# A change to a kernel

A Trainium2 kernel in Tile. Each change is traced through the code before it is run; then its result is given, and at the end why.

## The inputs

From the reference program:

~~~python
kernel_name = 'mk_gnn_resnorm_d1_gnn_128_55a191'
def setup_inputs(seed: int = 0):
    np.random.seed(seed)
    _w = jnp.asarray
    def _rec_inputs():
        import jax
        import jax.numpy as jnp
        _gk = jax.random.key(seed)
        x = -1.785e-05 + 0.08841 * jax.random.normal(jax.random.fold_in(_gk, 1), (50000, 128), jnp.float32)
        _s = jax.random.randint(jax.random.fold_in(_gk, 2), (400000,), 0, 50000, jnp.int32)
        _d = jax.random.randint(jax.random.fold_in(_gk, 3), (400000,), 0, 50000, jnp.int32)
        _loop = jnp.arange(50000, dtype=jnp.int32)
        src = jnp.concatenate([_s, _d, _loop])
        dst = jnp.concatenate([_d, _s, _loop])
        _o = jnp.argsort(dst, stable=True)
        src = src[_o]
        dst = dst[_o]
        edge_type_16 = jax.random.randint(jax.random.fold_in(_gk, 12), (850000,), 0, 16, jnp.int32)
        return x, src, dst, edge_type_16
    x, src, dst, edge_type_16 = _rec_inputs()
    def _L0_gnn_setup():
        import jax, jax.numpy as jnp
        import numpy as np
        N_ENT = 50000
        N_REL = 16
        N_BASES = 8
        H_DIM = 128
        N_EDGES = 800000
        def _rgcn_layer(h, src, dst, rel, basis, w_comp, loop_w, bias):
            W = jnp.einsum('rb,bio->rio', w_comp, basis)
            seg = dst.astype(jnp.int32) * N_REL + rel.astype(jnp.int32)
            agg = jax.ops.segment_sum(h[src], seg, num_segments=N_ENT * N_REL)
            agg = agg.reshape(N_ENT, N_REL, -1)
            msg = jnp.einsum('nri,rio->no', agg, W)
            out = msg + h @ loop_w + bias
            return jax.nn.relu(out)
        key = jax.random.key(seed)
        ks = jax.random.split(key, 12)
        s = 1.0 / np.sqrt(H_DIM)
        inp = {'entity_emb': jax.random.normal(ks[0], (N_ENT, H_DIM), jnp.float32) * s, 'basis1': jax.random.normal(ks[1], (N_BASES, H_DIM, H_DIM), jnp.float32) * s, 'w_comp1': jax.random.normal(ks[2], (N_REL, N_BASES), jnp.float32) * (1.0 / np.sqrt(N_BASES)), 'loop_w1': jax.random.normal(ks[3], (H_DIM, H_DIM), jnp.float32) * s, 'bias1': jnp.zeros((H_DIM,), jnp.float32), 'basis2': jax.random.normal(ks[4], (N_BASES, H_DIM, H_DIM), jnp.float32) * s, 'w_comp2': jax.random.normal(ks[5], (N_REL, N_BASES), jnp.float32) * (1.0 / np.sqrt(N_BASES)), 'loop_w2': jax.random.normal(ks[6], (H_DIM, H_DIM), jnp.float32) * s, 'bias2': jnp.zeros((H_DIM,), jnp.float32), 'src': jax.random.randint(ks[7], (N_EDGES,), 0, N_ENT, jnp.int32), 'dst': jax.random.randint(ks[8], (N_EDGES,), 0, N_ENT, jnp.int32), 'rel_type': jax.random.randint(ks[9], (N_EDGES,), 0, N_REL, jnp.int32)}
        return inp
    _L0_gnn_all = _L0_gnn_setup()
    _L0_gnn_in = {k: v for k, v in _L0_gnn_all.items() if k in ('basis1', 'w_comp1', 'loop_w1', 'bias1', 'basis2', 'w_comp2', 'loop_w2', 'bias2', )}
    del _L0_gnn_all
    return {
        "x": x,
        "src": src,
        "dst": dst,
        "edge_type_16": edge_type_16,
        "L0_gnn_basis1": _L0_gnn_in["basis1"],
        "L0_gnn_w_comp1": _L0_gnn_in["w_comp1"],
        "L0_gnn_loop_w1": _L0_gnn_in["loop_w1"],
        "L0_gnn_bias1": _L0_gnn_in["bias1"],
        "L0_gnn_basis2": _L0_gnn_in["basis2"],
        "L0_gnn_w_comp2": _L0_gnn_in["w_comp2"],
        "L0_gnn_loop_w2": _L0_gnn_in["loop_w2"],
        "L0_gnn_bias2": _L0_gnn_in["bias2"],
    }
~~~

## The kernel

This version passes the check below. Parts that the changes do not touch are left out, as marked.

~~~python
from contextlib import ExitStack
import concourse.bass as bass
import concourse.tile as tile
from concourse import mybir
from concourse._compat import with_exitstack
from concourse.bass import ds
F32 = mybir.dt.float32
# ... lines 8 to 13 stand in the diff
PSUM = bass.MemoryType.PSUM
DRAM = bass.MemoryType.DRAM
P = 128
EPR = 850000
ROW = 10
# ... lines 19 to 27 stand in the diff
def divisor(n, most):
    return max(d for d in range(1, most + 1) if n % d == 0)
@with_exitstack
def tile_rgcn_resnorm(
    ctx: ExitStack,
    tc: tile.TileContext,
    x: bass.AP,
    edges: bass.AP,
    row_last: bass.AP,
    basis1: bass.AP,
    w_comp1: bass.AP,
    loop_w1: bass.AP,
    bias1: bass.AP,
    basis2: bass.AP,
    w_comp2: bass.AP,
    loop_w2: bass.AP,
    bias2: bass.AP,
    out: bass.AP,
):
    nc = tc.nc
# ... lines 48 to 61 stand in the diff
    nc.gpsimd.iota(col, pattern=[[1, P]], base=0, channel_multiplier=0, allow_small_or_imprecise_dtypes=True)
    part = consts.tile([P, 1], F32, name="part")
# ... lines 64 to 70 stand in the diff
    steps = consts.tile([P, AT - 1], F32, name="steps")
    nc.gpsimd.iota(
        steps, pattern=[[NR, AT - 1]], base=NR, channel_multiplier=0, allow_small_or_imprecise_dtypes=True
    )
    passed = consts.tile([P, AT - 1], F32, name="passed")
    nc.vector.tensor_scalar(passed, steps, part, None, op0=OP.is_le)
    its_tile = consts.tile([P, 1], F32, name="its_tile")
    nc.vector.tensor_reduce(its_tile, passed, AX.X, OP.add)
    its_rel = consts.tile([P, 1], F32, name="its_rel")
    nc.vector.scalar_tensor_tensor(its_rel, its_tile, float(-NR), part, op0=OP.mult, op1=OP.add)
    one_tile = consts.tile([P, AT], F32, name="one_tile")
    nc.vector.tensor_scalar(one_tile, col[:, :AT], its_tile, None, op0=OP.is_equal)
    eps = consts.tile([P, 1], F32, name="eps")
    nc.vector.memset(eps, EPS)
    COMP, BASIS, LOOP, BIAS, EACH = [], [], [], [], []
    for n, (basis, w_comp, loop_w, bias) in enumerate(
        ((basis1, w_comp1, loop_w1, bias1), (basis2, w_comp2, loop_w2, bias2))
    ):
        bs = consts.tile([P, NB, D], F32, name=f"basis{n}")
        nc.scalar.dma_start(bs, basis.rearrange("b i o -> i b o"))
        BASIS.append(bs)
        wc = consts.tile([P, NR, NB], F32, name=f"comp{n}")
        nc.scalar.dma_start(
            wc, bass.AP(tensor=w_comp.tensor, offset=w_comp.offset, ap=[[0, P], [NB, NR], [1, NB]])
        )
        COMP.append(wc)
        lw = consts.tile([P, D], F32, name=f"loop{n}")
        nc.scalar.dma_start(lw, loop_w)
        LOOP.append(lw)
        b = consts.tile([P, D], F32, name=f"bias{n}")
        nc.scalar.dma_start(b, bass.AP(tensor=bias.tensor, offset=bias.offset, ap=[[0, P], [1, D]]))
        BIAS.append(b)
        ec = consts.tile([P, NB], F32, name=f"ec{n}")
        nc.scalar.dma_start(
            ec, bass.AP(tensor=w_comp.tensor, offset=w_comp.offset, ap=[[0, AT], [NB, NR], [1, NB]])
        )
        each = consts.tile([P, AT, NB], F32, name=f"each{n}")
        nc.vector.tensor_tensor(
            each,
            ec[:, None, :].to_broadcast([P, AT, NB]),
            one_tile[:, :, None].to_broadcast([P, AT, NB]),
            op=OP.mult,
        )
        EACH.append(each)
# ... lines 115 to 121 stand in the diff
        )
    def turned(h, m, sb):
        tp = ps_o.tile([P, D], F32, name="po")
        nc.tensor.transpose(tp[:, :m], h, ident[:m, :m])
        hT = sb.tile([P, P], F32, name="hT")
        nc.scalar.copy(hT[:, :m], tp[:, :m])
        return hT[:, :m]
# ... lines 129 to 266 stand in the diff
        mv = sb.tile([P, 2], F32, name="mv")
        nc.vector.bn_aggr(mv[:m], st[:m])
        sd = sb.tile([P, 1], F32, name="sd")
        nc.scalar.activation(sd[:m], mv[:m, 1:2], AF.Sqrt, bias=eps[:m])
        rs = sb.tile([P, 1], F32, name="rs")
        nc.vector.reciprocal(rs[:m], sd[:m])
        nm = sb.tile([P, 1], F32, name="nm")
        nc.vector.scalar_tensor_tensor(nm[:m], mv[:m, 0:1], -1.0, rs[:m], op0=OP.mult, op1=OP.mult)
        o = sb.tile([P, D], F32, name="o")
# ... lines 276 to 284 stand in the diff
                    engines=[mybir.EngineType.SP],
                    min_val=0,
                    max_val=N - P,
# ... lines 288 to 319 stand in the diff
                    nc.tensor.matmul(
                        ps[: k * WN], aT[:, b, : k * WN], BASIS[n][:, b, :], start=b == 0, stop=b == NB - 1
                    )
# ... lines 323 to 329 stand in the diff
                )
                pn = ps_n.tile([P, D], F32, name="pn")
                nc.tensor.matmul(pn, own[: k * WN], st[: k * WN], start=True, stop=not c)
                if c:
# ... lines 334 to 343 stand in the diff
                return kept, pn
            def ended(n, a, n0, xw):
                if n == 0:
                    h = sb.tile([P, D], F32, name="h")
                    nc.scalar.activation(h, a, AF.Relu)
                    nc.sync.dma_start(H1[ds(n0, P), :], h)
                else:
# ... lines 351 to 364 stand in the diff
                    xw = None
                    if n:
# ... lines 367 to 377 stand in the diff
                        grid[:, None, :WN].to_broadcast([P, ks, WN]),
                        key[:, c * K : c * K + ks, None].to_broadcast([P, ks, WN]),
                        op=OP.is_equal,
                    )
                    hot = hp.tile([P, K, NB, WN], F32, name="hot")
                    nc.vector.tensor_tensor(
                        hot[:, :ks],
                        pm[:, t0 : t0 + ks, :, None].to_broadcast([P, ks, NB, WN]),
                        own[:, :ks, None, :].to_broadcast([P, ks, NB, WN]),
                        op=OP.mult,
                    )
                    aT = hp.tile([P, NB, S], F32, name="aT")
                    for k in range(0, ks, PER):
                        m = min(PER, ks - k)
                        pa = ps_a.tile([P, BANK], F32, name="pa")
                        for i in range(m):
                            nc.tensor.matmul(
                                pa[:, i * NB * WN : (i + 1) * NB * WN],
                                g[:, k + i, :],
                                hot[:, k + i].rearrange("e b w -> e (b w)"),
                                start=True,
                                stop=True,
                            )
                        nc.scalar.copy(
                            aT[:, :, k * WN : (k + m) * WN].rearrange("d b (i w) -> d i b w", w=WN),
                            pa[:, : m * NB * WN].rearrange("d (i b w) -> d i b w", i=m, w=WN),
                        )
                        if k == 0 and late is not None:
                            kept = finish(kept, *late)
# ... lines 407 to 413 stand in the diff
        L2 = dram.tile([N, D], F32, name="L2")
        with tc.tile_pool(name="io", bufs=2) as io, tc.tile_pool(name="sbf", bufs=2) as sb:
            before = io.tile([P, P], F32, name="before", bufs=1)
            nc.vector.tensor_scalar(before, col, part, None, op0=OP.is_lt)
            def components(rl, p, n):
                hot = sb.tile([P, ROW, NR], F32, name="hot")
                nc.vector.tensor_tensor(
                    hot[:p],
                    col[:p, None, :NR].to_broadcast([p, ROW, NR]),
                    rl[:, :, None].to_broadcast([p, ROW, NR]),
                    op=OP.is_equal,
                )
                each = sb.tile([P, ROW, NB, NR], F32, name="each", bufs=1)
                nc.vector.tensor_tensor(
                    each[:p],
                    hot[:p, :, None, :].to_broadcast([p, ROW, NB, NR]),
                    COMP[n].rearrange("p r b -> p b r")[:p, None, :, :].to_broadcast([p, ROW, NB, NR]),
                    op=OP.mult,
                )
                comp = sb.tile([P, ROW, NB], F32, name="comp")
                nc.vector.tensor_reduce(comp[:p], each[:p], AX.X, OP.add)
                return comp[:p]
            def load(of, n0, k, m, name):
                t = io.tile([P, U, D], F32, name=name)
                nc.sync.dma_start(t[:m, :k, :], of[ds(n0, k * m), :].rearrange("(j p) d -> p j d", p=m))
                return t
            def looped(h, n, L, m, n0):
                op = ps_n.tile([P, D], F32, name="pn")
                nc.tensor.matmul(op[:m], turned(h, m, sb), LOOP[n], start=True, stop=True)
                s = sb.tile([P, D], F32, name="sl")
                nc.vector.tensor_add(s[:m], op[:m], BIAS[n][:m])
                nc.sync.dma_start(L[ds(n0, m), :], s[:m])
            def hidden_looped(s, xt, m, n0):
                t = sb.tile([P, D], F32, name="tf")
                nc.scalar.activation(t[:m], s, AF.Relu)
                nc.sync.dma_start(H1[ds(n0, m), :], t[:m])
                looped(t[:m], 1, L2, m, n0)
            def norm(s, xt, m, n0):
                t = sb.tile([P, D], F32, name="tf")
                nc.vector.scalar_tensor_tensor(t[:m], s, 0.0, xt, op0=OP.max, op1=OP.add)
                nc.sync.dma_start(out[ds(n0, m), :], normed(t[:m], m, sb)[:m])
            def nodes(of, then, also=None):
# ... lines 456 to 464 left out
            def added(h, n, L):
                def block(r0, p):
                    raw = io.tile([P, 3, ROW], I32, name="raw_f")
# ... lines 468 to 474 left out
                    to = io.tile([P, ROW], I32, name="to_f")
# ... lines 476 to 479 left out
                    for e in range(ROW):
# ... lines 481 to 484 left out
                        for b in range(NB):
                            if b % (BANK // D) == 0:
                                mb = ps_a.tile([P, BANK], F32, name="pa")
# ... lines 488 to 494 left out
                            of = mb[:p, b % (BANK // D) * D : (b % (BANK // D) + 1) * D]
                            by = comp[:, e, b : b + 1]
                            if b == 0:
                                nc.vector.tensor_scalar(msg[:p], of, by, None, op0=OP.mult)
                            else:
                                nc.vector.scalar_tensor_tensor(msg[:p], of, by, msg[:p], op0=OP.mult, op1=OP.add)
                        at = tf[:p, e : e + 1]
                        tp = ps_o.tile([P, D], F32, name="po")
                        nc.tensor.transpose(tp[:p, :p], at.to_broadcast([p, p]), ident[:p, :p])
                        same = sb.tile([P, P], F32, name="same")
                        nc.vector.tensor_scalar(same[:p, :p], tp[:p, :p], at, None, op0=OP.is_equal)
                        scr = sb.tile([P, P], F32, name="scr_f")
                        nb = sb.tile([P, 1], F32, name="nb")
                        nc.vector.scalar_tensor_tensor(
                            scr[:p, :p], same[:p, :p], 1.0, before[:p, :p], op0=OP.mult, op1=OP.mult, accum_out=nb[:p]
                        )
                        late = sb.tile([P, 1], F32, name="late")
                        nc.vector.tensor_scalar(late[:p], nb[:p], 0.0, float(N), op0=OP.is_gt, op1=OP.mult)
                        write = sb.tile([P, 1], I32, name="write")
                        nc.vector.tensor_add(write[:p], late[:p], at)
                        op = ps_n.tile([P, D], F32, name="pn")
                        nc.tensor.matmul(op[:p], same[:p, :p], msg[:p], start=True, stop=True)
                        old = sb.tile([P, D], F32, name="old")
                        gather(old[:p], L, to[:p, e : e + 1])
                        new = sb.tile([P, D], F32, name="new")
                        nc.vector.tensor_add(new[:p], op[:p], old[:p])
                        nc.gpsimd.indirect_dma_start(
                            out=L,
                            out_offset=bass.IndirectOffsetOnAxis(ap=write[:p, 0:1], axis=0),
                            in_=new[:p],
                            in_offset=None,
                            bounds_check=N - 1,
                            oob_is_err=False,
                        )
                with tc.For_i(0, E // ROW // P, 1) as i:
                    block(i * P, P)
                if E // ROW % P:
                    block(E // ROW // P * P, E // ROW % P)
            nodes(x, lambda h, xt, m, n0: looped(h, 0, L1, m, n0))
            added(x, 0, L1)
# ... lines 535 to 544 stand in the diff
    import concourse.bacc as _bacc
    nc = _bacc.Bacc("TRN2", target_bir_lowering=False, num_devices=1)
    args = [
        nc.dram_tensor(name, a.shape, mybir.dt.from_np(a.dtype), kind="ExternalInput").ap()
        for name, a in arrays.items()
    ]
    args.append(nc.dram_tensor("out_0_dram", arrays["in_x_dram"].shape, F32, kind="ExternalOutput").ap())
    with tile.TileContext(nc) as tc:
        tile_rgcn_resnorm(tc, *args)
    return nc
def laid_out(inputs):
    import numpy as np
    src, dst, rel = (np.asarray(inputs[k]).reshape(-1, EPR) for k in ("src", "dst", "edge_type_16"))
    arrays = {
        "x": np.asarray(inputs["x"]),
        "edges": np.concatenate([src, dst, rel], axis=1),
# ... lines 561 to 563 left out
def kernel(**inputs):
    from concourse.bass_utils import run_bass_kernel_spmd as _run
# ... lines 566 to 569 left out
~~~

## The check

Each version is built for the chip and then run in the instruction-level simulator with its race detector on. The run must end, and the outputs must be finite and agree with the reference within bounds. A version can fail by a data race, a semaphore race, a deadlock, NaN or inf, wrong values, a read of memory that it has not written, or a refusal by the build. The simulator fills memory that was never written with NaN and refuses most reads of bytes that still belong to an earlier tile. Tile gives a tile its slot at its first write; tiles of one tag take their slots in the order in which the code first writes them, while other ready work may be reordered; a deadlock over slots is found when the kernel is built.

## Change 1, to the kernel above

~~~diff
--- before.py
+++ after.py
@@ -8,6 +8,7 @@
 I32 = mybir.dt.int32
 BF16 = mybir.dt.bfloat16
 U8 = mybir.dt.uint8
+U16 = mybir.dt.uint16
 AF = mybir.ActivationFunctionType
 OP = mybir.AluOpType
 AX = mybir.AxisListType
@@ -19,9 +20,13 @@
 WN = 12
 K = P // WN
 S = K * WN
-BATCH = 8
+RUN = 672
+HALF = K // 2
+LIVE = HALF * P
+BITS = 6
 AT = 8
 PER = 5
+Q = AT // 2
 GATHERS = 6
 EPS = 1e-5
 BANK = 512
@@ -48,14 +53,17 @@
     N, D = x.shape
     NR, NB = w_comp1.shape
     E = edges.shape[1] // 3
-    n_tiles = -(-E // P)
-    C = -(-n_tiles // K)
-    assert D == P and N >= P and edges.shape[0] == 1 and AT * NR == P and PER * NB * WN <= BANK and AT * PER * NB <= BANK and K == 2 * PER and C >= 2 and E % ROW == 0
+    R = -(-E // RUN)
+    C = -(-R // 2)
+    NG, NL = -(-R // P), -(-C // P)
+    assert D == P and N >= P and edges.shape[0] == 1 and AT * NR == P and PER * NB * WN <= BANK and AT * PER * NB <= BANK and PER == HALF and S <= P and C >= 3 and N <= 1 << 16 and E % ROW == 0
     full, rest = divmod(N, P)
     U = divisor(full, 15)
     assert E < 1 << 24 and 2 * N < 1 << 24
     dram = ctx.enter_context(tc.tile_pool(name="dram", bufs=1, space=DRAM))
     H1 = dram.tile([N, D], F32, name="H1")
+    REL = dram.tile([NG * P, LIVE], U8, name="REL")
+    LREL = dram.tile([NL * P, P], U8, name="LREL")
     consts = ctx.enter_context(tc.tile_pool(name="consts", bufs=1))
     ps_c = ctx.enter_context(tc.tile_pool(name="ps_c", bufs=1, space=PSUM))
     col = consts.tile([P, P], F32, name="col")
@@ -64,7 +72,7 @@
     nc.gpsimd.iota(part, pattern=[[0, 1]], base=0, channel_multiplier=1, allow_small_or_imprecise_dtypes=True)
     ident = consts.tile([P, P], F32, name="ident")
     nc.vector.tensor_scalar(ident, col, part, None, op0=OP.is_equal)
-    fixed = ps_c.tile([P, 2, P], F32, name="fixed")
+    fixed = ps_c.tile([P, BANK // P, P], F32, name="fixed")
     grid, apart = fixed[:, 0, :], fixed[:, 1, :]
     nc.vector.tensor_copy(grid, col)
     nc.vector.tensor_scalar(apart, col, -1.0, part, op0=OP.mult, op1=OP.add)
@@ -115,7 +123,8 @@
     ps_a = ctx.enter_context(tc.tile_pool(name="ps_a", bufs=2, space=PSUM))
     ps_o = ctx.enter_context(tc.tile_pool(name="ps_o", bufs=1, space=PSUM))
     ps_n = ctx.enter_context(tc.tile_pool(name="ps_n", bufs=1, space=PSUM))
-    ps_m = ctx.enter_context(tc.tile_pool(name="ps_m", bufs=2, space=PSUM))
+    ps_m = ctx.enter_context(tc.tile_pool(name="ps_m", bufs=1, space=PSUM))
+    ps_h = ctx.enter_context(tc.tile_pool(name="ps_h", bufs=1, space=PSUM))
     def gather(to, of, idx):
         nc.gpsimd.indirect_dma_start(
             out=to, out_offset=None, in_=of, in_offset=bass.IndirectOffsetOnAxis(ap=idx, axis=0)
@@ -129,138 +138,277 @@
     def column(j, first, ap):
         return bass.AP(tensor=edges.tensor, offset=edges.offset + j * E + first, ap=ap)
     rows = [consts.tile([P, K, D], F32, name=f"g{i}") for i in range(GATHERS)]
-    n_first = 0
-    n_batches = -(-n_tiles // (P * BATCH))
-    src = consts.tile([P, n_batches * P * BATCH], I32, name="src")
-    key = consts.tile([P, n_batches * P * BATCH], F32, name="key")
+    src = consts.tile([P, NG * P * HALF], I32, name="src")
+    key = consts.tile([P, NG * P * HALF], BF16, name="key")
     base_i = consts.tile([1, C], I32, name="base_i")
     dist = consts.tile([P, C], F32, name="dist")
-    slot = consts.tile([P, C], F32, name="slot")
-    good = consts.tile([1, 1], I32, name="good")
-    with tc.tile_pool(name="meta1", bufs=1) as m1, tc.tile_pool(name="meta", bufs=2) as mp:
-        ones = m1.tile([P, P], F32, name="ones")
-        nc.vector.memset(ones, 1.0)
-        def looked_at(i):
-            raw = mp.tile([P, 2, BATCH, P], I32, name="raw")
-            e0 = i * P * BATCH * P
-            whole, part_of = divmod(min(E - e0, P * BATCH * P), BATCH * P)
-            flat = raw.rearrange("p j b e -> p j (b e)")
-            if whole < P:
-                nc.vector.memset(flat[:, 0, :], 0)
-                nc.vector.memset(flat[:, 1, :], N)
-            for j in range(2):
-                if whole:
-                    nc.sync.dma_start(flat[:whole, j, :], column(j, e0, [[BATCH * P, whole], [1, BATCH * P]]))
-                if part_of:
-                    nc.sync.dma_start(
-                        flat[whole : whole + 1, j, :part_of],
-                        column(j, e0 + whole * BATCH * P, [[part_of, 1], [1, part_of]]),
-                    )
-            return raw
-        raw = looked_at(0)
-        first_i = m1.tile([K, C], I32, name="first_i")
-        nc.vector.memset(first_i, N)
-        with nc.allow_non_contiguous_dma(reason="one word in P"):
-            nc.scalar.dma_start(first_i[:, : n_tiles // K], column(1, 0, [[P, K], [K * P, n_tiles // K], [1, 1]]))
-            if n_tiles % K:
-                nc.scalar.dma_start(
-                    first_i[: n_tiles % K, C - 1 :],
-                    column(1, (C - 1) * K * P, [[P, n_tiles % K], [1, 1], [1, 1]]),
-                )
-        picked = m1.tile([P, n_batches + 2], F32, name="picked")
-        nc.vector.memset(picked, 0.0)
-        for i in range(n_batches):
-            if i:
-                raw = looked_at(i)
-            tb = mp.tile([P, BATCH], F32, name="tb")
-            nc.vector.tensor_scalar(tb, raw[:, 1, :, 0], float(N - WN), None, op0=OP.min)
-            rel0 = mp.tile([P, BATCH, P], F32, name="rel0")
-            nc.vector.tensor_tensor(rel0, raw[:, 1], tb[:, :, None].to_broadcast([P, BATCH, P]), op=OP.subtract)
-            srcf = mp.tile([P, BATCH, P], F32, name="srcf")
-            nc.scalar.copy(srcf, raw[:, 0])
-            t0 = i * P * BATCH
-            for of, to in ((srcf, src), (rel0, key)):
-                at = to[:, t0 : t0 + P * BATCH].rearrange("e (p b) -> e b p", b=BATCH)
-                for b0 in range(0, BATCH, BANK // P):
-                    tp = ps_a.tile([P, BANK], F32, name="pa")
-                    for b in range(BANK // P):
-                        nc.tensor.transpose(tp[:, b * P : (b + 1) * P], of[:, b0 + b, :], ident)
-                    nc.scalar.copy(at[:, b0 : b0 + BANK // P, :], tp.rearrange("e (b p) -> e b p", p=P))
-            while n_first < min(GATHERS, C - 1) and (n_first + 1) * K <= (i + 1) * P * BATCH:
-                for k in range(K):
-                    gather(rows[n_first][:, k, :], x, src[:, n_first * K + k : n_first * K + k + 1])
-                n_first += 1
-            own = mp.tile([P, BATCH, P], F32, name="own")
-            nc.vector.tensor_scalar(own, rel0, 0.0, None, op0=OP.is_ge)
-            nc.vector.scalar_tensor_tensor(
-                own.rearrange("p b e -> p (b e)"),
-                rel0.rearrange("p b e -> p (b e)"),
-                float(WN),
-                own.rearrange("p b e -> p (b e)"),
-                op0=OP.is_lt,
-                op1=OP.mult,
-                accum_out=picked[:, i : i + 1],
+    slot = consts.tile([P, NG * P // 2], F32, name="slot")
+    before_first = consts.tile([P, 2], F32, name="before_first")
+    bad = consts.tile([1, 1], I32, name="bad")
+    squares = consts.tile([P, NG], F32, name="squares")
+    picked = consts.tile([P, 3 * NG + 3], F32, name="picked")
+    ones = consts.tile([P, 2 * RUN], F32, name="ones")
+    place = consts.tile([P, 2 * RUN], F32, name="place")
+    place64 = consts.tile([P, LIVE], F32, name="place64")
+    bit = fixed[:, 2:, :].rearrange("p a b -> p (a b)").bitcast(U8)
+    spread = [consts.tile([HALF, S], F32, name=f"spread{h}") for h in range(2)]
+    within = consts.tile([P, 1], F32, name="within")
+    nc.vector.memset(ones, 1.0)
+    nc.gpsimd.iota(place, pattern=[[1, 2 * RUN]], base=0, channel_multiplier=0, allow_small_or_imprecise_dtypes=True)
+    nc.gpsimd.iota(place64, pattern=[[64, LIVE]], base=0, channel_multiplier=0, allow_small_or_imprecise_dtypes=True)
+    nc.vector.memset(squares, 0.0)
+    nc.vector.memset(picked, 0.0)
+    def set_up(pool):
+        for h in range(2):
+            nc.gpsimd.iota(
+                spread[h],
+                pattern=[[1, S]],
+                base=-h * HALF * WN,
+                channel_multiplier=-WN,
+                allow_small_or_imprecise_dtypes=True,
             )
-        tile_base = m1.tile([K, C], F32, name="tile_base")
-        nc.vector.tensor_scalar(tile_base, first_i, float(N - WN), None, op0=OP.min)
-        base1 = m1.tile([1, C], F32, name="base1")
-        nc.vector.tensor_scalar(base1, tile_base[0:1], float(N - P), None, op0=OP.min)
-        nc.vector.memset(base1[:, 0:1], 0.0)
-        nc.vector.memset(base1[:, C - 1 :], float(N - P))
+            ahead = pool.tile([HALF, S], F32, name="ahead")
+            nc.vector.tensor_scalar(ahead, spread[h], 0.0, None, op0=OP.is_ge)
+            nc.vector.scalar_tensor_tensor(spread[h], spread[h], float(WN), ahead, op0=OP.is_lt, op1=OP.mult)
+        later = pool.tile([HALF, 1], F32, name="later")
+        nc.vector.tensor_scalar(later, part[:HALF], float(HALF), None, op0=OP.add)
+        po = ps_o.tile([P, D], F32, name="po")
+        nc.tensor.matmul(po[:S, :1], spread[0], part[:HALF], start=True, stop=False)
+        nc.tensor.matmul(po[:S, :1], spread[1], later, start=False, stop=True)
+        nc.vector.scalar_tensor_tensor(within[:S], po[:S, :1], float(-WN), part[:S], op0=OP.mult, op1=OP.add)
+        yield
+        first = pool.tile([1, C], I32, name="first")
+        with nc.allow_non_contiguous_dma(reason="one word in two runs"):
+            nc.sync.dma_start(first, column(1, 0, [[1, 1], [2 * RUN, C], [1, 1]]))
+        base1 = pool.tile([1, C], F32, name="base1")
+        nc.vector.tensor_scalar(base1, first, float(N - P), None, op0=OP.min)
         nc.vector.tensor_copy(base_i, base1)
-        spread = m1.tile([K, S], F32, name="spread")
-        nc.gpsimd.iota(
-            spread, pattern=[[1, S]], base=0, channel_multiplier=-WN, allow_small_or_imprecise_dtypes=True
-        )
-        ahead = m1.tile([K, S], F32, name="ahead")
-        nc.vector.tensor_scalar(ahead, spread, 0.0, None, op0=OP.is_ge)
-        nc.vector.scalar_tensor_tensor(spread, spread, float(WN), ahead, op0=OP.is_lt, op1=OP.mult)
-        base = m1.tile([P, C], F32, name="base")
-        within = m1.tile([P, 1], F32, name="within")
+        off = pool.tile([1, C], F32, name="off")
+        nc.vector.memset(off[:, C - 1 :], 0.0)
+        nc.vector.tensor_tensor(off[:, : C - 1], base1[:, 1:], base1[:, : C - 1], op=OP.subtract)
+        yield
+        for c0 in range(0, C, D):
+            k = min(D, C - c0)
+            po = ps_o.tile([P, D], F32, name="po")
+            nc.tensor.matmul(po[:, :k], ones[0:1, :P], off[:, c0 : c0 + k], start=True, stop=True)
+            nc.vector.tensor_copy(dist[:, c0 : c0 + k], po[:, :k])
+        yield
+        nc.vector.memset(off, float(N - 1))
+        nc.vector.tensor_copy(off[:, : C - 1], first[:, 1:])
+        nc.vector.tensor_tensor(off, off, base1, op=OP.subtract)
+        nc.vector.scalar_tensor_tensor(
+            off, off, float(P - 1), ones[0:1, :C], op0=OP.is_le, op1=OP.mult, accum_out=picked[0:1, 3 * NG : 3 * NG + 1]
+        )
+        nc.vector.tensor_tensor(off, base1, first, op=OP.subtract)
         po = ps_o.tile([P, D], F32, name="po")
-        nc.tensor.matmul(po[:S, :1], spread, part[:K, :], start=True, stop=True)
+        nc.tensor.matmul(po[:, :2], ones[0:1, :P], off[:, C - 2 :], start=True, stop=True)
+        nc.vector.tensor_copy(before_first, po[:, :2])
         nc.vector.scalar_tensor_tensor(
-            within[:S], po[:S, :1], float(-WN), part[:S], op0=OP.mult, op1=OP.add
-        )
-        for c0 in range(0, C, D):
-            cs = slice(c0, min(c0 + D, C))
-            k = cs.stop - c0
-            po = ps_o.tile([P, D], F32, name="po")
-            nc.tensor.matmul(po[:, :k], ones[0:1, :], base1[:, cs], start=True, stop=True)
-            nc.vector.tensor_copy(base[:, cs], po[:, :k])
-            po = ps_o.tile([P, D], F32, name="po")
-            nc.tensor.matmul(po[:S, :k], spread, tile_base[:, cs], start=True, stop=True)
-            nc.vector.scalar_tensor_tensor(
-                slot[:S, cs], po[:S, :k], within[:S], base[:S, cs], op0=OP.add, op1=OP.subtract
+            off[:, : C - 2],
+            off[:, : C - 2],
+            0.0,
+            ones[0:1, : C - 2],
+            op0=OP.is_equal,
+            op1=OP.mult,
+            accum_out=picked[0:1, 3 * NG + 1 : 3 * NG + 2],
+        )
+        nc.vector.tensor_scalar(picked[0:1, 3 * NG + 2 :], first[:, 0:1], 0.0, None, op0=OP.is_equal)
+        yield
+    def read(j, to, first, step, length):
+        whole = max(0, min(P, (E - length - first) // step + 1))
+        at = j * E + first
+        if whole:
+            nc.sync.dma_start(
+                to[:whole], bass.AP(tensor=edges.tensor, offset=edges.offset + at, ap=[[step, whole], [1, length]])
             )
-        nc.vector.memset(dist[:, C - 1 :], 0.0)
-        nc.vector.tensor_tensor(dist[:, : C - 1], base[:, 1:], base[:, : C - 1], op=OP.subtract)
-        near = m1.tile([P, C], F32, name="near")
-        nc.vector.tensor_scalar(near[0:1], dist[0:1], 0.0, None, op0=OP.is_ge)
+        left = min(E - first - whole * step, length)
+        if whole < P and left > 0:
+            nc.sync.dma_start(
+                to[whole : whole + 1, :left],
+                bass.AP(tensor=edges.tensor, offset=edges.offset + at + whole * step, ap=[[left, 1], [1, left]]),
+            )
+    def closed_up(word, of_bit, last, bits, wanted=None):
+        for b in range(bits):
+            step = 1 << b
+            end = last - step
+            if wanted is not None:
+                end = min(end, wanted + (1 << bits) - (2 << b))
+            of, value = of_bit(b)
+            for a in range(0, end, RUN):
+                k = min(RUN, end - a)
+                nc.vector.tensor_scalar(bit[:, :k], of[:, a + step : a + step + k], value, None, op0=OP.bitwise_and)
+                nc.vector.copy_predicated(word[:, a : a + k], bit[:, :k], word[:, a + step : a + step + k])
+            yield
+    def runs(g, pool):
+        r0 = g * P
+        m = min(P, R - r0)
+        s_i = pool.tile([P, RUN], I32, name="s_i")
+        d_i = pool.tile([P, RUN + 1], I32, name="d_i")
+        r_i = pool.tile([P, RUN], I32, name="r_i")
+        ends = r0 * RUN + P * RUN + 1 > E
+        if ends:
+            nc.vector.memset(s_i, 0)
+            nc.vector.memset(d_i, N)
+            nc.vector.memset(r_i, 0)
+        read(1, d_i, r0 * RUN, RUN, RUN + 1)
+        read(0, s_i, r0 * RUN, RUN, RUN)
+        read(2, r_i, r0 * RUN, RUN, RUN)
+        word = pool.tile([P, RUN], I32, name="word")
+        halves = word.bitcast(U16).rearrange("p (e h) -> p e h", h=2)
+        quarters = word.bitcast(U8).rearrange("p (e q) -> p e q", q=4)
+        first = pool.tile([P, 1], F32, name="run_first")
+        nc.vector.tensor_scalar(first, d_i[:, 0:1], -1.0, None, op0=OP.mult)
+        k_f = pool.tile([P, RUN], F32, name="k_f")
+        nc.scalar.activation(k_f, d_i[:, :RUN], AF.Identity, bias=first)
+        nc.scalar.copy(halves[:, :, 0], s_i)
+        nc.scalar.copy(quarters[:, :, 3], r_i)
+        loop = pool.tile([P, RUN], F32, name="loop_f")
+        nc.vector.tensor_tensor(loop, d_i[:, 1:], d_i[:, :RUN], op=OP.subtract)
+        nc.vector.scalar_tensor_tensor(quarters[:, :, 2], loop, 0.0, k_f, op0=OP.is_equal, op1=OP.mult)
+        loops = pool.tile([P, 1], F32, name="loops")
+        nc.vector.tensor_tensor(loops, d_i[:, RUN:], d_i[:, 0:1], op=OP.subtract)
+        taken = pool.tile([P, 1], F32, name="taken")
+        if ends:
+            nc.vector.tensor_scalar(taken, part, float(m - 1), float(RUN), op0=OP.is_lt, op1=OP.mult)
+            some = pool.tile([P, 1], F32, name="some")
+            nc.vector.tensor_scalar(
+                some, part, float(m - 1), float(min(RUN, E - (r0 + m - 1) * RUN)), op0=OP.is_equal, op1=OP.mult
+            )
+            nc.vector.tensor_add(taken, taken, some)
+            nc.vector.tensor_tensor(taken, taken, loops, op=OP.subtract)
+        else:
+            nc.vector.tensor_scalar(taken, loops, -1.0, float(RUN), op0=OP.mult, op1=OP.add)
+        nc.vector.tensor_scalar(taken, taken, 64.0, -64.0, op0=OP.mult, op1=OP.add)
+        yield
+        yield from closed_up(word, lambda b: (quarters[:, :, 2], 1 << b), RUN, BITS)
+        srcf = pool.tile([P, LIVE], F32, name="srcf")
+        nc.scalar.copy(srcf, halves[:, :LIVE, 0])
+        t0 = r0 * HALF
+        def put(of, to):
+            at = to[:, t0 : t0 + P * HALF].rearrange("e (r k) -> e k r", k=HALF)
+            for k0 in range(0, HALF, BANK // P):
+                m = min(BANK // P, HALF - k0)
+                tp = ps_a.tile([P, BANK], F32, name="pa")
+                for k in range(m):
+                    nc.tensor.transpose(tp[:, k * P : (k + 1) * P], of[:, (k0 + k) * P : (k0 + k + 1) * P], ident)
+                nc.scalar.copy(at[:, k0 : k0 + m, :], tp[:, : m * P].rearrange("e (k r) -> e k r", r=P))
+        put(srcf, src)
+        begin = pool.tile([P, HALF], F32, name="begin")
+        tiles = quarters[:, :LIVE, 2].rearrange("p (k e) -> p k e", e=P)
+        nc.vector.tensor_copy(begin, tiles[:, :, 0])
+        keyf = pool.tile([P, LIVE], F32, name="keyf")
+        nc.vector.tensor_tensor(
+            keyf.rearrange("p (k e) -> p k e", e=P),
+            tiles,
+            begin[:, :, None].to_broadcast([P, HALF, P]),
+            op=OP.subtract,
+        )
+        nc.vector.scalar_tensor_tensor(keyf, place64, taken, keyf, op0=OP.subtract, op1=OP.max)
+        put(keyf, key)
+        rel8 = pool.tile([P, LIVE], U8, name="rel8")
+        nc.scalar.copy(rel8, quarters[:, :LIVE, 3])
+        nc.sync.dma_start(REL[r0 : r0 + P], rel8)
+        yield
+        low = pool.tile([P, 1], I32, name="low")
+        nc.vector.memset(low, N)
+        with nc.allow_non_contiguous_dma(reason="one word in two runs"):
+            if m // 2:
+                nc.sync.dma_start(low[: m // 2 * 2], column(1, r0 * RUN, [[2 * RUN, m // 2], [0, 2], [1, 1]]))
+            if m % 2:
+                nc.sync.dma_start(low[m - 1 : m], column(1, (r0 + m - 1) * RUN, [[1, 1], [1, 1]]))
+        least = pool.tile([P, 1], F32, name="least")
+        nc.vector.tensor_scalar(least, low, float(N - P), None, op0=OP.min)
+        nc.vector.tensor_tensor(least, d_i[:, 0:1], least, op=OP.subtract)
+        nc.vector.tensor_scalar(begin, begin, least, None, op0=OP.add)
+        po = ps_o.tile([P, D], F32, name="po")
+        nc.tensor.transpose(po[:HALF, :], begin, ident)
+        offs = pool.tile([HALF, P], F32, name="offs")
+        nc.scalar.copy(offs, po[:HALF, :])
+        po = ps_o.tile([P, D], F32, name="po")
+        for h in range(2):
+            nc.tensor.matmul(
+                po[:S, : P // 2],
+                spread[h],
+                offs.rearrange("k (c h) -> k c h", h=2)[:, :, h],
+                start=h == 0,
+                stop=h == 1,
+            )
+        nc.vector.tensor_scalar(
+            slot[:S, g * P // 2 : (g + 1) * P // 2], po[:S, : P // 2], within[:S], None, op0=OP.add
+        )
+        yield
+        scr = pool.tile([P, RUN], F32, name="scr")
         nc.vector.scalar_tensor_tensor(
-            near[0:1],
-            dist[0:1],
-            float(P),
-            near[0:1],
+            scr, loop, 1.0, loop, op0=OP.mult, op1=OP.mult, accum_out=squares[:, g : g + 1]
+        )
+        yield
+        nc.vector.tensor_tensor(scr, s_i, d_i[:, :RUN], op=OP.is_equal)
+        yield
+        nc.vector.scalar_tensor_tensor(
+            scr, loop, 1.0, scr, op0=OP.is_equal, op1=OP.mult, accum_out=picked[:, 3 * g : 3 * g + 1]
+        )
+        yield
+        nc.vector.scalar_tensor_tensor(
+            scr[:, :LIVE],
+            keyf,
+            float(WN - 1),
+            ones[:, :LIVE],
             op0=OP.is_le,
             op1=OP.mult,
-            accum_out=picked[0:1, n_batches : n_batches + 1],
-        )
-        nc.vector.tensor_scalar(near[:S], slot[:S], 0.0, None, op0=OP.is_ge)
+            accum_out=picked[:, 3 * g + 1 : 3 * g + 2],
+        )
+        nc.vector.tensor_scalar(
+            picked[:, 3 * g + 2 : 3 * g + 3], loops, float((1 << BITS) - 1), None, op0=OP.is_le
+        )
+        yield
+    def loops_of(g, pool):
+        c0, length = g * P, 2 * RUN
+        d_i = pool.tile([P, length + 1], I32, name="ld_i")
+        r_i = pool.tile([P, length], I32, name="lr_i")
+        if c0 * length + P * length + 1 > E:
+            nc.vector.memset(d_i, N)
+            nc.vector.memset(r_i, 0)
+        read(1, d_i, c0 * length, length, length + 1)
+        read(2, r_i, c0 * length, length, length)
+        word = pool.tile([P, length], I32, name="l_word")
+        halves = word.bitcast(U16).rearrange("p (e h) -> p e h", h=2)
+        quarters = word.bitcast(U8).rearrange("p (e q) -> p e q", q=4)
+        nc.scalar.copy(halves[:, :, 1], r_i)
+        first = pool.tile([P, 1], F32, name="l_first")
+        nc.vector.tensor_copy(first, d_i[:, 0:1])
+        away = pool.tile([P, length], F32, name="l_away")
         nc.vector.scalar_tensor_tensor(
-            near[:S],
-            slot[:S],
-            float(P),
-            near[:S],
-            op0=OP.is_lt,
-            op1=OP.mult,
-            accum_out=picked[:S, n_batches + 1 :],
-        )
-        pick = m1.tile([P, 1], F32, name="pick")
-        nc.vector.tensor_reduce(pick, picked, AX.X, OP.add)
+            away, d_i[:, :length], first, place, op0=OP.subtract, op1=OP.subtract
+        )
+        yield
+        loop = pool.tile([P, length], F32, name="l_loop")
+        nc.vector.tensor_tensor(loop, d_i[:, 1:], d_i[:, :length], op=OP.subtract)
+        yield
+        nc.vector.scalar_tensor_tensor(halves[:, :, 0], away, -1.0, loop, op0=OP.mult, op1=OP.mult)
+        yield
+        yield from closed_up(
+            word, lambda b: (quarters[:, :, b // 8], 1 << b % 8), length, (length - 1).bit_length(), P
+        )
+        count = pool.tile([P, 1], F32, name="l_count")
+        nc.vector.tensor_tensor(count, d_i[:, length:], d_i[:, 0:1], op=OP.subtract)
+        none = pool.tile([P, P], F32, name="l_none")
+        nc.vector.tensor_scalar(none, col, count, float(NR), op0=OP.is_ge, op1=OP.mult)
+        rel8 = pool.tile([P, P], U8, name="l_rel8")
+        nc.vector.tensor_tensor(rel8, halves[:, :P, 1], none, op=OP.add)
+        nc.sync.dma_start(LREL[c0 : c0 + P], rel8)
+        yield
+    def count_up(pool):
+        pick = pool.tile([P, 2], F32, name="pick")
+        nc.vector.tensor_reduce(pick[:, 0:1], squares, AX.X, OP.add)
+        nc.vector.tensor_reduce(pick[:, 1:2], picked, AX.X, OP.add)
         total = ps_o.tile([P, D], F32, name="po")
-        nc.tensor.matmul(total[:1, :1], pick, ones[:, 0:1], start=True, stop=True)
-        nc.vector.tensor_scalar(good, total[:1, :1], float(E + C + S * C), None, op0=OP.is_equal)
+        nc.tensor.matmul(total[:1, :2], ones[:, 0:1], pick, start=True, stop=True)
+        off = pool.tile([1, 2], F32, name="off2")
+        nc.vector.tensor_scalar(off[:, 0:1], total[:1, 0:1], float(N), None, op0=OP.not_equal)
+        nc.vector.tensor_scalar(
+            off[:, 1:2], total[:1, 1:2], float(E + NG * P + C + (C - 2) + 1), None, op0=OP.not_equal
+        )
+        nc.vector.tensor_tensor(bad, off[:, 0:1], off[:, 1:2], op=OP.max)
     def normed(t, m, sb):
         st = sb.tile([P, 6], F32, name="st")
         nc.vector.bn_stats(st[:m], t)
@@ -276,9 +424,11 @@
         nc.scalar.activation(o[:m], t, AF.Identity, bias=nm[:m], scale=rs[:m])
         return o
     def chunked():
-        with tc.tile_pool(name="hp", bufs=2) as hp, tc.tile_pool(
-            name="sb", bufs=3
-        ) as sb:
+        with (
+            tc.tile_pool(name="pr", bufs=1) as pr,
+            tc.tile_pool(name="hp", bufs=2) as hp,
+            tc.tile_pool(name="sb", bufs=3) as sb,
+        ):
             def at(c):
                 return nc.values_load(
                     base_i[0:1, c : c + 1],
@@ -288,32 +438,35 @@
                     skip_runtime_bounds_check_because="bases are clamped to N - P, and no node is below 0",
                 )
             def weights(c, n):
-                rel = hp.tile([P, PER * P], I32, name="rel")
-                e0, of_one = c * K * P, PER * P
-                whole, part_of = divmod(min(E - e0, AT * of_one), of_one)
-                if whole < AT:
-                    nc.vector.memset(rel, NR)
-                if whole:
-                    nc.sync.dma_start(
-                        rel[: whole * NR], column(2, e0, [[of_one, whole], [0, NR], [1, of_one]])
-                    )
-                if part_of:
-                    nc.sync.dma_start(
-                        rel[whole * NR : (whole + 1) * NR, :part_of],
-                        column(2, e0 + whole * of_one, [[0, NR], [1, part_of]]),
-                    )
-                is_rel = hp.tile([P, PER * P], F32, name="is_rel")
+                rel = hp.tile([P, LIVE], U8, name="rel")
+                nc.sync.dma_start(
+                    rel,
+                    bass.AP(tensor=REL.tensor, offset=REL.offset + 2 * c * LIVE, ap=[[LIVE, AT], [0, NR], [1, LIVE]]),
+                )
+                lrel = hp.tile([Q * NR, P], U8, name="lrel")
+                nc.sync.dma_start(
+                    lrel, bass.AP(tensor=LREL.tensor, offset=LREL.offset + c * P, ap=[[P, Q], [0, NR], [1, P]])
+                )
+                is_rel = hp.tile([P, LIVE], F32, name="is_rel")
                 nc.vector.tensor_scalar(is_rel, rel, its_rel, None, op0=OP.is_equal)
-                pm = ps_m.tile([P, AT, PER * NB], F32, name="pm")
+                is_l = hp.tile([Q * NR, P], F32, name="is_l")
+                nc.vector.tensor_scalar(is_l, lrel, its_rel[: Q * NR], None, op0=OP.is_equal)
+                pm = ps_m.tile([P, (AT * PER + Q) * NB], F32, name="pm")
+                of = pm[:, : AT * PER * NB].rearrange("e (t j) -> e t j", t=AT)
                 for j in range(PER):
                     nc.tensor.matmul(
-                        pm[:, :, j * NB : (j + 1) * NB],
+                        of[:, :, j * NB : (j + 1) * NB],
                         is_rel[:, j * P : (j + 1) * P],
                         EACH[n],
                         start=True,
                         stop=True,
                     )
-                return pm.rearrange("e t (j b) -> e (t j) b", b=NB)
+                nc.tensor.matmul(
+                    pm[:, AT * PER * NB :], is_l, EACH[n][: Q * NR, :Q, :], start=True, stop=True
+                )
+                lw = hp.tile([P, Q, NB], F32, name="lw")
+                nc.scalar.copy(lw, pm[:, AT * PER * NB :].rearrange("e (c b) -> e c b", b=NB))
+                return pm[:, : AT * PER * NB].rearrange("e (t b) -> e t b", b=NB), lw
             def slots(c, k, aT, n):
                 ps = ps_n.tile([P, D], F32, name="ps")
                 for b in range(NB):
@@ -323,7 +476,35 @@
                 st = sb.tile([P, D], F32, name="slots")
                 nc.scalar.copy(st[: k * WN], ps[: k * WN])
                 return st
-            def nodes_of(c, k, st, kept, hw, n):
+            def loops(c, hT, lw, n):
+                if c >= C - 2:
+                    moved = sb.tile([P, P], F32, name="shift")
+                    nc.vector.tensor_scalar(
+                        moved, apart, before_first[:, c - C + 2 : c - C + 3], None, op0=OP.is_equal
+                    )
+                    po = ps_o.tile([P, D], F32, name="po")
+                    nc.tensor.matmul(po[:, :NB], moved, lw, start=True, stop=True)
+                    lw = sb.tile([P, NB], F32, name="lw_moved")
+                    nc.scalar.copy(lw, po[:, :NB])
+                by = sb.tile([P, NB, D], F32, name="by")
+                few = BANK // D
+                for b in range(0, NB, few):
+                    hb = ps_h.tile([P, BANK], F32, name="hb")
+                    nc.tensor.matmul(
+                        hb, hT, BASIS[n][:, b : b + few, :].rearrange("p b d -> p (b d)"), start=True, stop=True
+                    )
+                    nc.vector.tensor_tensor(
+                        by[:, b : b + few, :],
+                        hb.rearrange("p (b d) -> p b d", d=D),
+                        lw[:, b : b + few, None].to_broadcast([P, few, D]),
+                        op=OP.mult,
+                    )
+                ls = sb.tile([P, D], F32, name="ls")
+                nc.vector.tensor_reduce(ls, by.rearrange("p b d -> p d b"), AX.X, OP.add)
+                return ls
+            def nodes_of(c, k, st, kept, hw, lw, n):
+                hT = turned(hw, P, sb)
+                ls = loops(c, hT, lw, n)
                 own = sb.tile([P, P], F32, name="own")
                 nc.vector.tensor_scalar(
                     own[: k * WN], grid[: k * WN, :P], slot[: k * WN, c : c + 1], None, op0=OP.is_equal
@@ -334,10 +515,11 @@
                     shift = sb.tile([P, P], F32, name="shift")
                     nc.vector.tensor_scalar(shift, apart, dist[:, c - 1 : c], None, op0=OP.is_equal)
                     nc.tensor.matmul(pn, shift, kept, start=False, stop=True)
+                nc.vector.tensor_add(pn, pn, ls)
                 kept = sb.tile([P, D], F32, name="kept")
                 nc.scalar.copy(kept, pn)
                 po = ps_o.tile([P, D], F32, name="po")
-                nc.tensor.matmul(po, turned(hw, P, sb), LOOP[n], start=True, stop=True)
+                nc.tensor.matmul(po, hT, LOOP[n], start=True, stop=True)
                 s = sb.tile([P, D], F32, name="s")
                 nc.vector.tensor_add(s, po, BIAS[n])
                 nc.vector.tensor_add(pn, pn, s)
@@ -351,14 +533,35 @@
                     t = sb.tile([P, D], F32, name="t")
                     nc.vector.scalar_tensor_tensor(t, a, 0.0, xw, op0=OP.max, op1=OP.add)
                     nc.sync.dma_start(out[ds(n0, P), :], normed(t, P, sb))
+            def done(steps):
+                for _ in steps:
+                    pass
+            done(runs(0, pr))
+            done(set_up(pr))
+            some = {}
             for n, of in enumerate((x, H1)):
                 kept, late = None, None
-                def finish(kept, c, k, aT, hw, n0, xw):
-                    kept, a = nodes_of(c, k, slots(c, k, aT, n), kept, hw, n)
+                def finish(kept, c, k, aT, hw, lw, n0, xw):
+                    kept, a = nodes_of(c, k, slots(c, k, aT, n), kept, hw, lw, n)
                     ended(n, a, n0, xw)
                     return kept
                 for c in range(C):
-                    ks = min(K, n_tiles - c * K)
+                    if n == 0:
+                        g, i = divmod(c, P // 2)
+                        if i == 4 and g + 1 < NG:
+                            some["runs"] = runs(g + 1, pr)
+                        if c == 0:
+                            done_loops = loops_of(0, pr)
+                        g, i = divmod(c, P)
+                        if i == P * 3 // 4 and g + 1 < NL:
+                            some["loops"] = loops_of(g + 1, pr)
+                        for of_kind in tuple(some):
+                            next(some[of_kind], None)
+                        if c % (P // 2) == P // 2 - 10:
+                            done(some.pop("runs", ()))
+                        if c % P == P - 4:
+                            done(some.pop("loops", ()))
+                    ks = HALF * min(2, R - 2 * c)
                     n0 = at(c)
                     hw = sb.tile([P, D], F32, name="hw")
                     nc.sync.dma_start(hw, of[ds(n0, P), :])
@@ -367,11 +570,13 @@
                         xw = sb.tile([P, D], F32, name="xw")
                         nc.sync.dma_start(xw, x[ds(n0, P), :])
                     g = rows[(n * C + c) % GATHERS]
-                    for k in range(ks if n or c >= n_first else 0):
+                    for k in range(ks):
                         gather(g[:, k, :], of, src[:, c * K + k : c * K + k + 1])
-                    if c % (AT * PER // K) == 0:
-                        pm = weights(c, n)
-                    t0 = c % (AT * PER // K) * K
+                    if n == 0 and c == 0:
+                        done(done_loops)
+                    if c % Q == 0:
+                        pm, lws = weights(c, n)
+                    t0 = c % Q * K
                     own = hp.tile([P, K, WN], F32, name="own")
                     nc.vector.tensor_tensor(
                         own[:, :ks],
@@ -407,7 +612,9 @@
                             late = None
                     if late is not None:
                         kept = finish(kept, *late)
-                    late = c, ks, aT, hw, n0, xw
+                    late = c, ks, aT, hw, lws[:, c % Q, :], n0, xw
+                    if n == 0 and c == C - 1:
+                        count_up(pr)
                 finish(kept, *late)
     def summed():
         L1 = dram.tile([N, D], F32, name="L1")
@@ -535,10 +742,9 @@
             nodes(L1, hidden_looped)
             added(H1, 1, L2)
             nodes(L2, norm, also=x)
-    every = nc.values_load(good[0:1, 0:1], min_val=0, max_val=1)
-    with tc.If(every > 0) as found:
-        chunked()
-    with found.Else():
+    chunked()
+    wrong = nc.values_load(bad[0:1, 0:1], min_val=0, max_val=1)
+    with tc.If(wrong > 0):
         summed()
 _BASIS = ["basis1", "w_comp1", "loop_w1", "bias1", "basis2", "w_comp2", "loop_w2", "bias2"]
 def build(arrays):
~~~

### Trace

1. The hunks in order.
- Constants: `RUN = 672`, `HALF = 5`, `LIVE = 640`, `BITS = 6`, `Q = 4`; K = 10, S = 120.
- Sizes: R, C, NG, NL; DRAM tiles `REL`, `LREL`.
- `fixed` grows to [P, 4, P] fp32.
- `ps_m` goes to bufs=1; new pool `ps_h`.
- The metadata block becomes the generators `set_up`, `closed_up`, `runs`, `loops_of` and the plain functions `read`, `count_up`; `bit` is a U8 view of `fixed[:, 2:, :]`.
- `chunked` gains pool `pr`; `weights` reads `REL`/`LREL`; new `loops`; `pn += ls`.
- The generators are stepped inside the chunk loop; `chunked()` runs always, `summed()` under `If(wrong > 0)`.

2. Numbers. E = 850000. R = ceil(1264.9) = 1265, C = 633, NG = 10, NL = 5. The assert: 5·8·12 = 480 ≤ 512, 8·5·8 = 320 ≤ 512, PER = HALF = 5, 50000 ≤ 65536. All hold.

3. PSUM banks. `fixed` 512 fp32 = 1 bank, `pa` 2, `po` 1, `ps_n` tags `ps` and `pn` 2, `pm` (40+4)·8 = 352 fp32 = 1, `hb` 1. The total is 8 of 8, which fits exactly.

4. `bit`. The line is `bit = fixed[:, 2:, :].rearrange(...).bitcast(U8)`, and `fixed` comes from `ps_c`, a pool with `space=PSUM`. So `bit` is [128, 1024] one-byte elements in PSUM, at a static address, bytes 1024 to 2047 of the bank. Who writes it? `closed_up`: `nc.vector.tensor_scalar(bit[:, :k], of[:, a + step : a + step + k], value, None, op0=OP.bitwise_and)`. First trip, from `done(runs(0, pr))`: b = 0, step = 1, end = 671, a = 0, k = 671. VectorE writes 671 uint8 elements into PSUM. Is that operand legal? The Trainium skill, in "PSUM — Partial Sum Buffer", states that a write whose start address lies in PSUM must have a 4-byte dtype, that the compiler back end's verifier checks this, and that it applies the rule at a static address; only a register-held offset slips through. This offset is static and the dtype is 1 byte. The build for the chip has grounds to refuse this instruction, and it appears in every `closed_up` call.

5. The same page warns what such a write does if it runs: each narrow element replaces its whole 4-byte word. Four neighbouring mask bytes would collapse into one, so `copy_predicated(word..., bit[:, :k], ...)` would see a broken mask. The read side is legal: reads of PSUM take any dtype at element alignment, and `bit` is the one PSUM input. Bounds: k ≤ 672 ≤ 1024. The write, not the read, is the fault.

6. Other PSUM writes. `tensor_add(pn, pn, ls)` is fp32 with one PSUM input. `tensor_tensor(by, hb, lw...)` has `hb` in PSUM and `lw` in SBUF, since `lw` was copied out of `pm` by ScalarE. The transposes in `put` take fp32 `srcf` and `keyf`, and the bf16 `key` is written in SBUF. These are legal.

7. SBUF, per partition. `consts`: `src` 6400·4 = 25600, `key` 12800, `rows` 6·5120 = 30720, `ones` and `place` 5376 each, `place64` 2560, `dist` 2532, `base_i` 2532, `slot` 2560, weights about 11400, small tiles about 3000: about 105 KB. `pr`: `runs` about 7·2688 + 2·2560 + 1200 = 25 KB, `loops_of` 5·5376 + 700 = 27.6 KB, `set_up` 3·2532 + 500 = 8 KB: about 61 KB. `hp` ×2: `hot` 3840, `aT` 3840, `is_rel` 2560, `rel` 640, the rest 1300: 24.4 KB. `sb` ×3: `by` 4096 plus about twelve tiles of 512: about 31 KB. The sum is about 221 KB. That stands above the roughly 208 KiB (212992 bytes) usable that the Trainium skill gives in "SBUF — State Buffer".

8. A closer count of step 7. `consts`: 25600 + 12800 + 30720 + 10752 + 2560 + 2532·2 + 2560 = 90056; per layer `basis` 4096, `comp` 512, `loop` 512, `bias` 512, `ec` 32, `each` 256 = 5920, twice 11840; `col`, `ident` 1024, `spread` 960, small tiles about 500: 104380. `pr`: 25100 + 27600 + 8100 = 60800. `hp`: (3840 + 3840 + 2560 + 640 + 128 + 512 + 128 + 480)·2 = 24256. `sb`: `by` 4096, and `hT`, `slots`, `shift`, `ls`, `own`, `kept`, `s`, `h`, `t`, `hw`, `xw`, `o` at 512 each = 6144, small ones about 150: 10390·3 = 31170. Total about 220600 bytes: over 212992, under the 229376 active bytes. Whether it fits depends on whether the descriptor scratch is reserved in this build, which the printed lines do not show. If it does not fit, the outcome is again a refusal at build.

9. `REL` reads. `weights(c)` for c = 632 reads rows 1264 to 1271 of 1280; `runs(9)` writes `REL[1152:1280]` whole. For c = 60 it reads rows 120 to 127 only, written by `runs(0)`. At c = 64 rows 128 onward are needed; `runs(1)` starts at c = 4 and is drained at c = 54. `LREL` rows 128 to 131 are read at c = 128, and `loops_of(1)` is drained at c = 124. Row 635 is below 640. Each writer precedes its reader in trace order, and Tile tracks these DRAM tiles.

10. Last group. `runs(9)`: r0 = 1152, m = 113, `ends` true, so the three memsets cover the partitions that `read` skips. `read` for `d_i`: whole = (850000 − 673 − 774144)//672 + 1 = 112, left = 850000 − 774144 − 75264 = 592, inside the column. Chunk 632 has ks = 5, and `slots` reads `aT[:, b, :60]`, which the single `k = 0` trip writes.

11. `slot`, `within`, `spread`. `runs(0)` reads `spread[h]` and `within[:S]` in its fourth section. The order of the calls is `done(runs(0, pr))` and then `done(set_up(pr))`, and `set_up` is the only writer of `spread` and `within`. So `matmul(po[:S, :P//2], spread[h], ...)` in `runs(0)` is traced before the `iota` into `spread[h]`. That is a read before the first write of those tiles: either a build complaint or a read of unwritten SBUF when run.

12. The accumulation in `pm`. Six matmuls, each `start=True, stop=True`, on disjoint columns of one bank; none accumulates, so cleared bits do no harm. `pn` is added to by VectorE only after its group stops.

13. Weighing. Two faults hold on every schedule: the uint8 VectorE write into PSUM at a static address (step 4), and the read of `spread` and `within` before `set_up` writes them (step 11). The SBUF total (step 8) is a possible third. The build comes before the simulation, and the narrow PSUM write also comes earlier in `runs(0)` than the `spread` matmul. The forecast is a refusal by the build, with the unwritten read as the next outcome should the build accept the write.

Verdict before the run: the build refuses it (chance of passing: 4 in 100).

### Result

The version was refused by the build.

~~~text
ValueError: Not enough space for pool "sb" with 30.5625 kb per partition, max_allocated=0 in MemoryType.SB. There was 22.34375 kb per partition left
  Pool allocated at kernel.py:430
  line 773, in kernel: nc = build(arrays)
  line 759, in build: tile_rgcn_resnorm(tc, *args)
~~~

## Trying a fix

Steps 7 and 8 found it: pool "sb" asks 30.5625 kb where 22.34375 kb is left, 8416 bytes short. One-slot `by` and a `RUN`-wide `ones` free 10880. Steps 4 and 11 are mended too: `bit` moves to SBUF, `set_up` precedes `runs(0)`.

~~~diff
--- before.py
+++ after.py
@@ -73,5 +73,5 @@
     ident = consts.tile([P, P], F32, name="ident")
     nc.vector.tensor_scalar(ident, col, part, None, op0=OP.is_equal)
-    fixed = ps_c.tile([P, BANK // P, P], F32, name="fixed")
+    fixed = ps_c.tile([P, 2, P], F32, name="fixed")
     grid, apart = fixed[:, 0, :], fixed[:, 1, :]
     nc.vector.tensor_copy(grid, col)
@@ -148,8 +148,8 @@
     squares = consts.tile([P, NG], F32, name="squares")
     picked = consts.tile([P, 3 * NG + 3], F32, name="picked")
-    ones = consts.tile([P, 2 * RUN], F32, name="ones")
+    ones = consts.tile([P, RUN], F32, name="ones")
     place = consts.tile([P, 2 * RUN], F32, name="place")
     place64 = consts.tile([P, LIVE], F32, name="place64")
-    bit = fixed[:, 2:, :].rearrange("p a b -> p (a b)").bitcast(U8)
+    bit = consts.tile([P, RUN], U8, name="bit")
     spread = [consts.tile([HALF, S], F32, name=f"spread{h}") for h in range(2)]
     within = consts.tile([P, 1], F32, name="within")
@@ -487,5 +487,5 @@
                     lw = sb.tile([P, NB], F32, name="lw_moved")
                     nc.scalar.copy(lw, po[:, :NB])
-                by = sb.tile([P, NB, D], F32, name="by")
+                by = sb.tile([P, NB, D], F32, name="by", bufs=1)
                 few = BANK // D
                 for b in range(0, NB, few):
@@ -537,6 +537,6 @@
                 for _ in steps:
                     pass
+            done(set_up(pr))
             done(runs(0, pr))
-            done(set_up(pr))
             some = {}
             for n, of in enumerate((x, H1)):
~~~

`sb` falls to 22.5625 kb. The shorter `ones` adds 2.625 kb to what is left and `bit` takes 0.65625, which makes 24.3125 kb, so 1.75 kb stays free. `ones` is read to column 640 at most. One slot of `by` cannot deadlock, since each use ends in its `tensor_reduce`. `spread` and `within` are now written before they are read. The remaining risk is the untested packed-word code, `copy_predicated` on int32 above all. Chance of passing: 72 in 100.

The patched version passed the check.

The run confirms that the patched pools fit and that the build and the check accept the whole version, which was not run on a chip. The patch cures the fault that the message reports. It gives up the rotation of `by` over three slots and the place of `bit` in PSUM. The hunks for `bit` and for the order of `set_up` and `runs(0, pr)` were not tested alone, so the run does not show that either was needed.

## Why change 1 failed

Pools that are open together add up, and each tag takes its largest tile once per slot. The limit is the roughly 208 KiB that the Trainium skill gives in "SBUF — State Buffer". Before the change, `meta1` and `meta` stood in a `with` block that closed before `chunked` opened `hp` and `sb`, so their space was free again, and `sb` held no `by`. Now `pr` stays open beside them.

On a chip. The build refuses this version, so no program exists and nothing reaches a chip.

The trace in hindsight. The outcome was reached mainly by another cause. Step 13 rested on step 4, the uint8 write into `bit`, which the message does not report; its refusal was not shown by any run. The real cause is in steps 7 and 8, with `sb` at 31170 bytes against the true 31296. Step 8 left open whether the scratch is reserved, and step 13 called this "a possible third"; the space left matches the 208 KiB limit. Step 11 holds by the code: `runs(0)` reads `spread[h]` and `within` before `set_up` writes them, but the build stopped before any run could show it. The patched version has neither: `bit` is in SBUF, and `done(set_up(pr))` precedes `done(runs(0, pr))`.

To carry over. When a change adds or enlarges tiles, slots or pools, add up every open SBUF pool per partition as tag size times `bufs` and compare with about 208 KiB, not 224 KiB. A total above that limit is a refusal to rank first, and a large new tile in a `bufs=3` pool counts three times unless it is given its own `bufs`.
